# Splitting the leftover-slot transposes of the expert phase by stack, with fewer warm-up matmuls

A Trainium2 kernel in raw Bass, reviewed for correctness before it was run.

## The reference

~~~python
import numpy as np
import jax
import jax.numpy as jnp
def _softmax(x, axis=-1):
    return jax.nn.softmax(x, axis=axis)
def _gelu(x):
    return jax.nn.gelu(x, approximate=True)
def _silu(x):
    return jax.nn.silu(x)
def _sigmoid(x):
    return jax.nn.sigmoid(x)
def _layernorm(x, axis=-1, eps=1e-05):
    m = jnp.mean(x, axis=axis, keepdims=True)
    v = jnp.var(x, axis=axis, keepdims=True)
    return (x - m) / jnp.sqrt(v + eps)
def _scatter_add(tgt, idx, src, axis=0):
    return tgt.at[idx].add(src)
def _segment_sum(src, seg, n):
    return jax.ops.segment_sum(src, seg, n)
kernel_name = 'mk_xattn_ffn_d1_seqx_r8_f7d8eb'
def setup_inputs(seed: int=0):
    np.random.seed(seed)
    _w = jnp.asarray
    def _rec_inputs():
        import jax
        import jax.numpy as jnp
        _rk = jax.random.key(seed)
        x = 4.136e-05 + 0.9999 * jax.random.normal(jax.random.fold_in(_rk, 1), (32, 56, 128), jnp.float32)
        _lenS = 56 - jax.random.randint(jax.random.fold_in(_rk, 7), (32,), 0, max(1, 56 // 4) + 1, jnp.int32)
        _lenS2 = 1500 - jax.random.randint(jax.random.fold_in(_rk, 8), (32,), 0, max(1, 1500 // 4) + 1, jnp.int32)
        _ctx_1024P = jax.random.normal(jax.random.fold_in(_rk, 11), (32, 16, 128), jnp.float32)
        _ctx_1024c = jax.random.dirichlet(jax.random.fold_in(_rk, 511), 0.3 * jnp.ones((16,), jnp.float32), (32, 1500))
        _ctx_1024t = jnp.einsum('bsk,bkd->bsd', _ctx_1024c, _ctx_1024P)
        _ctx_1024t = _ctx_1024t * jax.lax.rsqrt(jnp.mean(jnp.square(_ctx_1024t)) + 1e-12) * 0.953939
        ctx_1024 = 7.22013e-05 + 1.00017 * (_ctx_1024t + 0.3 * jax.random.normal(jax.random.fold_in(_rk, 611), (32, 1500, 128), jnp.float32))
        _validS = jnp.arange(56)[None, :] < _lenS[:, None]
        _validS2 = jnp.arange(1500)[None, :] < _lenS2[:, None]
        _causal = jnp.tril(jnp.ones((56, 56), dtype=bool))
        mask_BxSxS2_bf1 = jnp.ones((32, 56, 1500), dtype=bool)
        return (x, ctx_1024, mask_BxSxS2_bf1)
    x, ctx_1024, mask_BxSxS2_bf1 = _rec_inputs()
    def _L0_xattn_setup():
        import jax, jax.numpy as jnp
        import numpy as np
        B, T, C, H = (4, 256, 128, 16)
        HD = C // H
        key = jax.random.key(seed)
        ks = jax.random.split(key, 8)
        s = 0.02
        return {'k': jax.random.normal(ks[0], (B, T, C), jnp.float32), 'q': jax.random.normal(ks[1], (B, T, C), jnp.float32), 'v': jax.random.normal(ks[2], (B, T, C), jnp.float32), 'mask': jnp.ones((B, T, T), dtype=bool), 'Wk': jax.random.normal(ks[3], (C, C), jnp.float32) * s, 'bk': jnp.zeros((C,), jnp.float32), 'Wq': jax.random.normal(ks[4], (C, C), jnp.float32) * s, 'bq': jnp.zeros((C,), jnp.float32), 'Wv': jax.random.normal(ks[5], (C, C), jnp.float32) * s, 'bv': jnp.zeros((C,), jnp.float32), 'Wo': jax.random.normal(ks[6], (C, C), jnp.float32) * s, 'bo': jnp.zeros((C,), jnp.float32)}
    _L0_xattn_all = _L0_xattn_setup()
    _L0_xattn_in = {k: v for k, v in _L0_xattn_all.items() if k in ('Wk', 'bk', 'Wq', 'bq', 'Wv', 'bv', 'Wo', 'bo')}
    del _L0_xattn_all
    def _L0_ffn_setup():
        import jax, jax.numpy as jnp
        import numpy as np
        D_MODEL = 128
        FF = 512
        E = 8
        TOP_K = 2
        CAP_FACTOR = 1.25
        B, T = (4, 256)
        def _moe_forward(x, gate_w, gate_b, w1, b1, w2, b2):
            Bb, Tt, d = x.shape
            S = Bb * Tt
            C = int(CAP_FACTOR * S / E)
            xf = x.reshape(S, d)
            logits = xf @ gate_w + gate_b
            probs = jax.nn.softmax(logits, axis=1)
            topk_p, topk_i = jax.lax.top_k(probs, TOP_K)
            topk_pn = topk_p / jnp.sum(topk_p, axis=1, keepdims=True)
            rows = jnp.arange(S)
            w_te = jnp.zeros((S, E), xf.dtype).at[rows[:, None], topk_i].set(topk_pn)
            mask = jnp.zeros((S, E), bool).at[rows[:, None], topk_i].set(True)
            rank = jnp.cumsum(mask.astype(jnp.int32), axis=0)
            slot = jnp.where(mask & (rank <= C), rank - 1, C)
            e_grid = jnp.broadcast_to(jnp.arange(E), (S, E))
            t_grid = jnp.broadcast_to(rows[:, None], (S, E))
            buf = jnp.full((E, C + 1), S, jnp.int32).at[e_grid, slot].set(t_grid)
            idx = buf[:, :C]
            valid = idx < S
            x_pad = jnp.concatenate([xf, jnp.zeros((1, d), xf.dtype)], axis=0)
            xin = x_pad[idx]
            h = jax.nn.relu(jnp.einsum('ecd,edh->ech', xin, w1) + b1[:, None, :])
            out = jnp.einsum('ech,ehd->ecd', h, w2) + b2[:, None, :]
            w_pad = jnp.concatenate([w_te, jnp.zeros((1, E), xf.dtype)], axis=0)
            tok_w = w_pad[idx, jnp.arange(E)[:, None]]
            out = out * jnp.where(valid, tok_w, 0.0)[:, :, None]
            final = jnp.zeros((S + 1, d), xf.dtype).at[idx.reshape(-1)].add(out.reshape(-1, d))[:S]
            return final.reshape(Bb, Tt, d)
        key = jax.random.key(seed)
        ks = jax.random.split(key, 7)
        s = 0.02
        return {'x': jax.random.normal(ks[0], (B, T, D_MODEL), jnp.float32), 'gate_w': jax.random.normal(ks[1], (D_MODEL, E), jnp.float32) * s, 'gate_b': jnp.zeros((E,), jnp.float32), 'w1': jax.random.normal(ks[2], (E, D_MODEL, FF), jnp.float32) * s, 'b1': jnp.zeros((E, FF), jnp.float32), 'w2': jax.random.normal(ks[3], (E, FF, D_MODEL), jnp.float32) * s, 'b2': jnp.zeros((E, D_MODEL), jnp.float32)}
    _L0_ffn_all = _L0_ffn_setup()
    _L0_ffn_in = {k: v for k, v in _L0_ffn_all.items() if k in ('gate_w', 'gate_b', 'w1', 'b1', 'w2', 'b2')}
    del _L0_ffn_all
    return {'x': x, 'ctx_1024': ctx_1024, 'mask_BxSxS2_bf1': mask_BxSxS2_bf1, 'L0_xattn_Wk': _L0_xattn_in['Wk'], 'L0_xattn_bk': _L0_xattn_in['bk'], 'L0_xattn_Wq': _L0_xattn_in['Wq'], 'L0_xattn_bq': _L0_xattn_in['bq'], 'L0_xattn_Wv': _L0_xattn_in['Wv'], 'L0_xattn_bv': _L0_xattn_in['bv'], 'L0_xattn_Wo': _L0_xattn_in['Wo'], 'L0_xattn_bo': _L0_xattn_in['bo'], 'L0_ffn_gate_w': _L0_ffn_in['gate_w'], 'L0_ffn_gate_b': _L0_ffn_in['gate_b'], 'L0_ffn_w1': _L0_ffn_in['w1'], 'L0_ffn_b1': _L0_ffn_in['b1'], 'L0_ffn_w2': _L0_ffn_in['w2'], 'L0_ffn_b2': _L0_ffn_in['b2']}
def reference(x, ctx_1024, mask_BxSxS2_bf1, L0_xattn_Wk, L0_xattn_bk, L0_xattn_Wq, L0_xattn_bq, L0_xattn_Wv, L0_xattn_bv, L0_xattn_Wo, L0_xattn_bo, L0_ffn_gate_w, L0_ffn_gate_b, L0_ffn_w1, L0_ffn_b1, L0_ffn_w2, L0_ffn_b2):
    import jax
    import jax.numpy as jnp
    def _L0_xattn_ref(k, q, v, mask, Wk, bk, Wq, bq, Wv, bv, Wo, bo):
        import jax, jax.numpy as jnp
        import numpy as np
        B, T, C, H = (4, 256, 128, 16)
        HD = C // H
        Bn, Tk, Cn = k.shape
        Tq = q.shape[1]
        hd = Cn // H
        kp = (k @ Wk + bk).reshape(Bn, Tk, H, hd).transpose(0, 2, 1, 3)
        qp = (q @ Wq + bq).reshape(Bn, Tq, H, hd).transpose(0, 2, 1, 3)
        vp = (v @ Wv + bv).reshape(Bn, Tk, H, hd).transpose(0, 2, 1, 3)
        att = jnp.einsum('bhqd,bhkd->bhqk', qp, kp) * (1.0 / jnp.sqrt(jnp.float32(hd)))
        causal = jnp.tril(jnp.ones((Tq, Tk), dtype=bool))
        m = causal[None, None, :, :] & mask[:, None, :, :]
        att = jnp.where(m, att, jnp.float32(-1000000000.0))
        att = jax.nn.softmax(att, axis=-1)
        y = jnp.einsum('bhqk,bhkd->bhqd', att, vp)
        y = y.transpose(0, 2, 1, 3).reshape(Bn, Tq, Cn)
        return y @ Wo + bo
    def _L0_ffn_ref(x, gate_w, gate_b, w1, b1, w2, b2):
        import jax, jax.numpy as jnp
        import numpy as np
        D_MODEL = 128
        FF = 512
        E = 8
        TOP_K = 2
        CAP_FACTOR = 1.25
        B, T = (4, 256)
        def _moe_forward(x, gate_w, gate_b, w1, b1, w2, b2):
            Bb, Tt, d = x.shape
            S = Bb * Tt
            C = int(CAP_FACTOR * S / E)
            xf = x.reshape(S, d)
            logits = xf @ gate_w + gate_b
            probs = jax.nn.softmax(logits, axis=1)
            topk_p, topk_i = jax.lax.top_k(probs, TOP_K)
            topk_pn = topk_p / jnp.sum(topk_p, axis=1, keepdims=True)
            rows = jnp.arange(S)
            w_te = jnp.zeros((S, E), xf.dtype).at[rows[:, None], topk_i].set(topk_pn)
            mask = jnp.zeros((S, E), bool).at[rows[:, None], topk_i].set(True)
            rank = jnp.cumsum(mask.astype(jnp.int32), axis=0)
            slot = jnp.where(mask & (rank <= C), rank - 1, C)
            e_grid = jnp.broadcast_to(jnp.arange(E), (S, E))
            t_grid = jnp.broadcast_to(rows[:, None], (S, E))
            buf = jnp.full((E, C + 1), S, jnp.int32).at[e_grid, slot].set(t_grid)
            idx = buf[:, :C]
            valid = idx < S
            x_pad = jnp.concatenate([xf, jnp.zeros((1, d), xf.dtype)], axis=0)
            xin = x_pad[idx]
            h = jax.nn.relu(jnp.einsum('ecd,edh->ech', xin, w1) + b1[:, None, :])
            out = jnp.einsum('ech,ehd->ecd', h, w2) + b2[:, None, :]
            w_pad = jnp.concatenate([w_te, jnp.zeros((1, E), xf.dtype)], axis=0)
            tok_w = w_pad[idx, jnp.arange(E)[:, None]]
            out = out * jnp.where(valid, tok_w, 0.0)[:, :, None]
            final = jnp.zeros((S + 1, d), xf.dtype).at[idx.reshape(-1)].add(out.reshape(-1, d))[:S]
            return final.reshape(Bb, Tt, d)
        return _moe_forward(x, gate_w, gate_b, w1, b1, w2, b2)
    x = x + _L0_xattn_ref(ctx_1024, _layernorm(x, axis=-1), ctx_1024, mask_BxSxS2_bf1, L0_xattn_Wk, L0_xattn_bk, L0_xattn_Wq, L0_xattn_bq, L0_xattn_Wv, L0_xattn_bv, L0_xattn_Wo, L0_xattn_bo)
    x = x + _L0_ffn_ref(_layernorm(x, axis=-1), L0_ffn_gate_w, L0_ffn_gate_b, L0_ffn_w1, L0_ffn_b1, L0_ffn_w2, L0_ffn_b2)
    return x
_drawn_inputs = setup_inputs
def setup_inputs(seed=0):
    import zlib
    import numpy as np
    out = dict(_drawn_inputs(seed))
    spreads = {'L0_xattn_bk': (0.0, 2.0),
     'L0_xattn_bq': (0.0, 2.0),
     'L0_xattn_bv': (0.0, 0.308),
     'L0_xattn_bo': (0.0, 0.1),
     'L0_ffn_gate_b': (0.0, 0.1),
     'L0_ffn_b1': (0.0, 0.495),
     'L0_ffn_b2': (0.0, 0.1)}
    factors = {'L0_xattn_Wk': 8.0, 'L0_xattn_Wq': 8.0}
    for name, (base, spread) in spreads.items():
        noise = np.random.default_rng([zlib.crc32(name.encode()), seed]).standard_normal(out[name].shape)
        drawn = base * np.exp(spread * noise) if base else spread * noise
        out[name] = jnp.asarray(drawn.astype(out[name].dtype))
    for name, factor in factors.items():
        out[name] = (out[name] * factor).astype(out[name].dtype)
    return out
~~~

## The kernel before

This version passed the check below.

Parts that the change does not touch are left out, as marked.

~~~python
from contextlib import ExitStack
import numpy as np
import concourse.bass as bass
from concourse import mybir
B, S, S2, D = 32, 56, 1500, 128
H, HD = 16, 8
E, FF, TOP_K = 8, 512, 2
CAP = int(1.25 * B * S / E)
FULL, REST, STACK = 2, 32, 4
SLOTS = 128 * FULL + REST
STACKS, RESTS = E // STACK, E // STACK + 1
HIDS = STACK + 1
PAD = 64
PAIRS = B // 2
GP = 2
GROUPS = PAIRS // GP
GT = GP * 2 * PAD
UNITS = 2 * PAIRS
KEYS = S + 1
HP = H // 2
SLAB, SLABS = 32, 4
SH = SLAB // HD
VW = 2 * (HD + 1)
FC = FF // 128
WEIGHT, TOKEN, LOWER, MEAN, RSTD = D, D + E, D + E + 1, D + E + 2, D + E + 3
REC = D + E + 4
SINGLE = PAIRS - 4
ROUTED = [(n, 2) for n in range(0, SINGLE, 2)] + [(n, 1) for n in range(SINGLE, PAIRS)]
ROUTE_OF = {first + i: r for r, (first, size) in enumerate(ROUTED) for i in range(size)}
LAST_OF = {first + size - 1: r for r, (first, size) in enumerate(ROUTED)}
RANKS_IN = {6: 0} | {LAST + 4: r for LAST, r in LAST_OF.items() if 1 < LAST < SINGLE}
ZR, ZC = 3, 512
N_DST = TOP_K * PAIRS * 128
FAR = 8192.0
GONE = -1.0e30
CHUNKS = [(n, 4) for n in range(0, PAIRS, 4)]
KQ = 4
KCH = 25
N_KCH = S2 // KQ // KCH
WARM_START, WARM_SCATTER, WARM_LANDING = 11, 5, 6
CB_BEFORE, CB_VALID, CB_CAUSAL, CB_BASE, CB_ONE = 128, 256, 384, 384 + S, 384 + S + GP * E
CB = CB_ONE + 128
WQK_LAST, WQK_HEAD, WQK_EXPERT, WQK_TOKEN = 2 * D + 3, 2 * D + 3 + E, 2 * D + 3 + E + SH, 2 * D + 3 + 2 * E + SH
WQK_ROW, WQK_OWN = WQK_TOKEN + PAIRS, WQK_TOKEN + PAIRS + RESTS
WQK = WQK_OWN + RESTS * STACK
OUT = D + E
WVO_GB, WVO_BO = 2 * D + E, 2 * D + E + GP * E
WVO = WVO_BO + D
WG_GATE, WG_CENTRE, WG_BO = D, D + E, 2 * D + E
WG = WG_BO + 1
SCALE = float(1.0 / np.sqrt(np.float32(HD)))
def bank_order():
    uses = {b: [] for b in "ABCDEFGH"}
    uses["A"] += [("k", 0), ("k", 1), ("gates", 0), ("q", 1), ("mix", 0), ("k", 2), ("q", 2), ("v", 2)]
    uses["B"] += [("kept", 0), ("norm", 1), ("mean", 0), ("v", 0), ("gate_x", 0), ("gate_t", 0), ("y", 0), ("out", 0)]
# ... lines 56 to 72 left out
PLACE = bank_order()
# ... lines 74 to 79 left out
def build(nc, x, x_t, ctx_t, ctx, mask, wqk, wvo, wg, consts_b, w1, b1, w2, b2, out):
    f32, bf16, i32, u8 = mybir.dt.float32, mybir.dt.bfloat16, mybir.dt.int32, mybir.dt.uint8
    ALU, ACT, X = mybir.AluOpType, mybir.ActivationFunctionType, mybir.AxisListType.X
    add, sub, mult = ALU.add, ALU.subtract, ALU.mult
    with ExitStack() as stack:
        def sb(name, shape, dt=f32):
            return stack.enter_context(nc.sbuf_tensor(name, shape, dt))
        def sem(name):
            return stack.enter_context(nc.semaphore(name))
        def dram(name, shape, dt=f32):
            return nc.dram_tensor(name, shape, dt, kind="Internal").ap()
# ... lines 91 to 173 left out
        score_p = stack.enter_context(nc.psum_tensor("score_p", [128, SLABS, 512], f32))
        bank = [score_p[:, i, :] for i in range(SLABS)]
        bank += [stack.enter_context(nc.psum_tensor(f"bank{i}", [128, 512], f32)) for i in range(SLABS, 8)]
        named = dict(zip("EFGH", bank[0:SLABS])) | {b: t[:, :] for b, t in zip("ABCD", bank[4:8])}
        score_v = score_p[:, :, 0:SH * KEYS].rearrange("q i (h k) -> q i h k", k=KEYS)
        x_in = [sem(f"x_in{i}") for i in range(3)]
        ctx_in = [sem(f"ctx_in{i}") for i in range(3)]
        wqk_in, mask_in, wvo_in, wb_in, consts_in, wg_in, xT_in = (
            sem(n) for n in ("wqk_in", "mask_in", "wvo_in", "wb_in", "consts_in", "wg_in", "xT_in"))
        mean_done, slow_dma, slow_step = (
            sem(n) for n in ("mean_done", "slow_dma", "slow_step"))
        slots_cleared, choices_cleared, zeros_done, empties_done = (
            sem(n) for n in ("slots_cleared", "choices_cleared", "zeros_done", "empties_done"))
        passed = {n: sem(f"passed_{n}") for n in ("dve", "pool", "act")}
        const_step, warm_done, one_done, mask_d, mf_d, some_d, bias_done, bias_late, bias_gone, probs_clear, vals_clear = (
            sem(n) for n in ("const_step", "warm_done", "one_done", "mask_d", "mf_d", "some_d", "bias_done", "bias_late", "bias_gone",
                             "probs_clear", "vals_clear"))
        table_in = sem("table_in")
        ident_done, heads_clear, bk_head_done = sem("ident_done"), sem("heads_clear"), sem("bk_head_done")
        flag_step, flag_done, bqs_done = (sem(n) for n in ("flag_step", "flag_done", "bqs_done"))
        gate_clear, gate_w_d, gate_x_d = (sem(n) for n in ("gate_clear", "gate_w_d", "gate_x_d"))
        nb_d, late_step, late_d, den_d, first_d = (sem(n) for n in ("nb_d", "late_step", "late_d", "den_d", "first_d"))
        vals_first, minus_d = sem("vals_first"), sem("minus_d")
        xr_last, sent = sem("xr_last"), sem("sent")
        stat1_d, mv1_d, ve1_d, rs1_d, xn_v, xn_g, xbo_d, keys_first = (
            sem(n) for n in ("stat1_d", "mv1_d", "ve1_d", "rs1_d", "xn_v", "xn_g", "xbo_d", "keys_first"))
        filled = {b: sem(f"filled_{b}") for b in "ABCDEFGH"}
        emptied = {b: sem(f"emptied_{b}") for b in "ABCDEFGH"}
        score_d, max_d, sub_d, rden_d = (sem(n) for n in ("score_d", "max_d", "sub_d", "rden_d"))
        stat2_d, mv2_d, ve2_d, rs2_d = (sem(n) for n in ("stat2_d", "mv2_d", "ve2_d", "rs2_d"))
        logits_d, top_d, top_i_d, onehot_d, ratio_d, weigh_step, weigh_d, taken_d, earlier_d, place, slot_d, token_d, lower_d = (
            sem(n) for n in ("logits_d", "top_d", "top_i_d", "onehot_d", "ratio_d", "weigh_step", "weigh_d", "taken_d", "earlier_d",
                             "place", "slot_d", "token_d", "lower_d"))
        disp_out = sem("disp_out")
        w1_in, w2_in = sem("w1_in"), sem("w2_in")
        xg_in = [sem(f"xg_in{e}") for e in range(E)]
        xgn_d, xrn_d = sem("xgn_d"), sem("xrn_d")
        xgT_d, xgT_ev, up_d, hid_a, hid_v = (sem(n) for n in ("xgT_d", "xgT_ev", "up_d", "hid_a", "hid_v"))
        down_d, b2w_d, upper_d, dst_d, ow_d = (sem(n) for n in ("down_d", "b2w_d", "upper_d", "dst_d", "ow_d"))
        xr_in, xrT_d, xrT_ev, rest_step, rest_set, rest_down_d, rest_ow_d, b2_rest_in = (
            sem(n) for n in ("xr_in", "xrT_d", "xrT_ev", "rest_step", "rest_set", "rest_down_d", "rest_ow_d", "b2_rest_in"))
        comb_out = [sem(f"comb_out{i}") for i in range(2)]
        rest_clear, comb_rest, comb_last = sem("rest_clear"), sem("comb_rest"), sem("comb_last")
# ... lines 217 to 253 left out
        def _(sp):
# ... lines 255 to 270 left out
            sp.dma_start(b2_s[:], b2.partition_broadcast(128).rearrange("p (e d) -> p e d", e=E)).then_inc(wb_in, 16)
            sp.wait_ge(rest_clear, 2)
            for k, c, e in rest_places():
                sp.dma_start(b2_rest[REST * c:REST * (c + 1), k, :], b2[D * e:D * (e + 1)].partition_broadcast(REST))\
                    .then_inc(b2_rest_in, 16)
            sp.dma_start(w1_s[:], w1v).then_inc(w1_in, 16)
            sp.dma_start(w2_s[:], w2v).then_inc(w2_in, 16)
            sp.wait_ge(disp_out, 16 * TOP_K * PAIRS)
            for e in range(E):
                if e == 1:
                    sp.wait_ge(xg_in[0], 16)
                sp.dma_start(xg[:, e], slots_d[SLOTS * e:SLOTS * e + 128 * FULL].rearrange("(t p) r -> p t r", p=128))\
                    .then_inc(xg_in[e], 16)
                if e == 0:
                    sp.dma_start(xr[:, 1], slots_d.rearrange("(k c s) r -> k c s r", c=STACK, s=SLOTS)[1, :, 128 * FULL:])\
                        .then_inc(xr_in, 16)
            sp.wait_ge(comb_out[0], 16 * FULL * 4)
            sp.wait_ge(comb_out[1], 16 * FULL * 3)
            sp.wait_ge(comb_rest, 16 * 2)
            sp.dma_start(chosen[:, 0], choice_v[:, 0]).then_inc(lower_in, 16)
            sp.wait_ge(comb_out[1], 16 * FULL * 4)
            sp.wait_ge(comb_last, 16)
            for c in (0, 2):
                load_upper(sp, c)
            for c in (0, 2):
                store(sp, c)
            sp.wait_ge(out_out, 16 * len(CHUNKS))
            sp.wait_ge(slots_cleared, 16)
            sp.wait_ge(choices_cleared, 16 * TOP_K)
        @block.gpsimd
        def _(pool):
            gp = nc.gpsimd
            gp.memset(ident[:], 0.0).then_inc(const_step, 1)
            gp.memset(minus_half[:], -0.5).then_inc(const_step, 1)
            pool.wait_ge(const_step, 2)
            gp.affine_select(out=ident[:], in_=ident[:], compare_op=ALU.not_equal, fill=1.0, base=0,
                             pattern=[[-1, 128]], channel_multiplier=1).then_inc(ident_done, 1)
            gp.memset(mean[:], 0.0).then_inc(const_step, 1)
# ... lines 309 to 313 left out
            def keep(tiles):
                n = tiles.stop - tiles.start
                gp.tensor_copy(mf[:, tiles, :], m8[:, tiles, :]).then_inc(mf_d, 1)
                pool.wait_ge(mf_d, 1 if tiles.start == 0 else 2)
                gp.tensor_tensor(mc[:, tiles, :], mf[:, tiles, :], causal.unsqueeze(1).broadcast_to([128, n, S]), mult)\
                    .then_inc(mask_d, 1)
# ... lines 320 to 323 left out
            def normalise(t):
# ... lines 325 to 327 left out
                pool.wait_ge(minus_d, t)
                gp.tensor_tensor(nb1[:, pairs], minus1[:, pairs], rs1[:, pairs], mult).then_inc(nb_d, 1)
                pool.wait_ge(nb_d, t)
                hold(pool, passed["pool"])
                for n in range(GP * t, GP * (t + 1)):
                    gp.tensor_scalar(xn[:, n, :], xs[:, n, :], rs1[:, n:n + 1], nb1[:, n:n + 1], mult, add).then_inc(xn_g, 1)
            def means():
                pool.wait_ge(flag_done, 1)
                flag = pool.value_load(all_gone[0:1, 0:1], min_val=0, max_val=1)
                with pool.If(flag > 0):
# ... lines 338 to 352 left out
                    for w in range(KQ):
                        gp.tensor_tensor(mean[:], mean[:], quarter[:, w, :], add).then_inc(slow_step, 1)
                        pool.wait_ge(slow_step, N_KCH * KCH + 2 + w)
                    gp.tensor_scalar(mean[:], mean[:], 1.0 / S2, None, mult).then_inc(slow_step, 1)
                    pool.wait_ge(slow_step, N_KCH * KCH + 2 + KQ)
                pool.sem_inc(mean_done, 1)
            def power2(n):
                pool.wait_ge(mv2_d, n + 1)
                gp.tensor_scalar(ve2[:, n:n + 1], x2[:, n, RSTD:RSTD + 1], 1e-5, None, add).then_inc(ve2_d, 1)
                pool.wait_ge(ve2_d, n + 1)
                gp.tensor_tensor(x2[:, n, RSTD:RSTD + 1], ve2[:, n:n + 1], minus_half[:, 0:1], ALU.pow).then_inc(rs2_d, 1)
            def weigh(r):
                first, size = ROUTED[r]
# ... lines 366 to 368 left out
                pool.wait_ge(first_d, r + 1)
                gp.tensor_tensor(weight[:, 1, tiles], weight[:, 0, tiles], ratio[:, tiles], mult).then_inc(weigh_step, 1)
                pool.wait_ge(weigh_step, 2 * r + 1)
                gp.tensor_tensor(shares[:, :, tiles], onehot[:, :, tiles],
                                 weight[:, :, tiles].unsqueeze(3).broadcast_to([128, TOP_K, size, E]), mult).then_inc(weigh_step, 1)
                pool.wait_ge(weigh_step, 2 * r + 2)
                gp.tensor_tensor(x2[:, tiles, WEIGHT:WEIGHT + E], shares[:, 0, tiles], shares[:, 1, tiles], add).then_inc(weigh_d, 1)
# ... lines 376 to 381 left out
            def scatter(n, k):
# ... lines 383 to 393 left out
                gp.indirect_dma_start(
                    out=slots_d, out_offset=bass.IndirectOffsetOnAxis(ap=slot_i[:, k, n:n + 1], axis=0),
                    in_=x2[:, n, :], in_offset=None, bounds_check=E * SLOTS - 1, oob_is_err=False).then_inc(disp_out, 16)
            def add_bo(t):
                gp.tensor_tensor(x2[:, GP * t:GP * (t + 1), 0:D], xs[:, GP * t:GP * (t + 1), :],
# ... lines 399 to 472 left out
        def _(act):
# ... lines 474 to 479 left out
            act.wait_ge(one_done, 1)
            sc.activation(rows_kept[:], one_row[0:1, 0:1], ACT.Exp).then_inc(table_in, 1)
            def empty_queries(t):
                wait_filled(act, "q", t)
# ... lines 484 to 497 left out
            def empty_norm(t):
                wait_filled(act, "norm", t)
                sc.activation(xnT[t % 2][:], at("norm", t)[:, 0:GT], ACT.Copy).then_inc(emptied_by("norm", t), 1)
            def copy_values(t, bank_part):
                projected = bank_part.rearrange("k (p h two d) -> k p h two d", p=GP, two=2, d=HD)
# ... lines 503 to 527 left out
            def ratios(n):
                act.wait_ge(top_d, n + 1)
                sc.activation(ratio[:, n:n + 1], top[:, n, 0:1], ACT.Exp, bias=top[:, n, 1:2], scale=-1.0).then_inc(ratio_d, 1)
            def dens(r):
                first, size = ROUTED[r]
                act.wait_ge(ratio_d, first + size)
                sc.activation(den[:, first:first + size], ratio[:, first:first + size], ACT.Copy, bias=1.0).then_inc(den_d, 1)
            act.wait_ge(wqk_in, 16)
            act.wait_ge(bk_head_done, 1)
# ... lines 537 to 539 left out
            act.wait_ge(mask_d, 2)
            sc.activation(bias[:, GP:, 0:S], mc[:, GP:, :], ACT.Copy, bias=GONE, scale=-GONE).then_inc(bias_late, 1)
            empty_keys(1)
            empty_norm(1)
            act.wait_ge(gate_clear, 1)
            wait_filled(act, "gates", 0)
            sc.activation(gate_c[:, 0:E], at("gates", 0)[:, 0:E], ACT.Copy).then_inc(emptied_by("gates", 0), 1)
            wait_filled(act, "mean", 0)
            for i in range(3):
                act.wait_ge(ctx_in[i], 16)
            sc.activation(ctxT[:, :, S], at("mean", 0)[:, 0:B], ACT.Copy).then_inc(emptied_by("mean", 0), 1)
            exponential(0)
            empty_queries(1)
# ... lines 553 to 558 left out
            sc.activation(wvo_s[:, 2 * D:2 * D + E], at("gate_w", 0)[:, 0:E], ACT.Copy)
            sc.activation(gate_bo[:], at("gate_w", 0)[:, E:E + 1], ACT.Copy).then_inc(emptied_by("gate_w", 0), 1)
            exponential(1)
            empty_keys(2)
            wait_filled(act, "gate_x", 0)
            wait_emptied(act, "gate_w", 0)
            sc.activation(gate_xT[:], at("gate_x", 0), ACT.Identity, bias=gate_bo[:]).then_inc(emptied_by("gate_x", 0), 1)
            empty_queries(2)
            exponential(2)
# ... lines 568 to 570 left out
            for n in range(4, PAIRS):
# ... lines 572 to 580 left out
                if n % 2 == 0:
                    empty_y(n - 2)
                    if g + 1 < GROUPS:
                        empty_keys(g + 1)
                        empty_norm(g + 1)
                else:
                    if g + 1 < GROUPS:
                        empty_queries(g + 1)
                    empty_y(n - 2)
                    if g + 1 < GROUPS:
                        empty_v(g + 1)
            exponential(PAIRS - 1)
            ratios(PAIRS - 4)
            dens(ROUTE_OF[PAIRS - 4])
            empty_y(PAIRS - 2)
            empty_y(PAIRS - 1)
            for n in range(PAIRS - 3, PAIRS):
                ratios(n)
                dens(ROUTE_OF[n])
            act.wait_ge(wb_in, 32)
            act.wait_ge(disp_out, 16 * TOP_K * PAIRS)
            by_expert = slots_d.rearrange("(k c s) r -> k c s r", c=STACK, s=SLOTS)[:, :, 128 * FULL:]
            act.dma_start(xr[:, 0], by_expert[0]).then_inc(xr_in, 16)
            act.dma_start(xr[0:REST, STACKS], by_expert[STACKS - 1, STACK - 1]).then_inc(xr_last, 16)
            def empty_rest():
                act.wait_ge(xrT_d, 1)
                sc.activation(xgT[:, :, 128 * FULL:SLOTS], bank[6][:, 0:REST * E].rearrange("d (e r) -> d e r", r=REST), ACT.Copy)\
                    .then_inc(xrT_ev, 1)
            def expert(e, i):
                act.wait_ge(xgT_d, e + 1)
                sc.activation(xgT[:, e, 0:128 * FULL], bank[4 + i][:, 0:128 * FULL], ACT.Copy).then_inc(xgT_ev, 1)
                if e == 0:
                    empty_rest()
                for f in (0, 2):
                    act.wait_ge(up_d, FC * e + f + 1)
                    sc.activation(hid[e % HIDS][:, f, :], bank[f][:, 0:SLOTS], ACT.Relu, bias=b1_s[:, e, f:f + 1])\
                        .then_inc(hid_a, 1)
            for e in range(E):
                expert(e, e % 2)
            act.wait_ge(comb_out[1], 16 * FULL * 4)
            act.wait_ge(comb_last, 16)
            for c in (1, 3):
                load_upper(act, c)
            for c in (1, 3):
                store(act, c)
        @block.vector
        def _(dve):
            ve = nc.vector
# ... lines 629 to 632 left out
            def spread(t):
# ... lines 634 to 640 left out
                if t > 0:
                    ve.tensor_scalar(minus1[:, pairs], mv1[:, pairs, 0], -1.0, None, mult).then_inc(minus_d, 1)
            def statistics1(t):
                moments(t)
                spread(t)
            def normalise(t):
                dve.wait_ge(rs1_d, t + 1)
                hold(dve, passed["dve"])
                for n in range(GP * t, GP * (t + 1)):
                    ve.tensor_scalar(xn[:, n, :], xs[:, n, :], mv1[:, n, 0:1], rs1[:, n:n + 1], sub, mult).then_inc(xn_v, 1)
            def any_kept(tiles, step):
                dve.wait_ge(mask_d, step + 1)
# ... lines 653 to 662 left out
            def subtract(n):
# ... lines 664 to 669 left out
                ve.tensor_tensor(probs[p][:].rearrange("q (i h) k -> q i h k", h=SH)[:, :, :, 0:KEYS], score_v,
                                 largest.unsqueeze(3).broadcast_to([128, SLABS, SH, KEYS]), sub).then_inc(sub_d, 1)
            def divide(n):
                p = n % GP
# ... lines 674 to 679 left out
                ve.tensor_tensor(y[:, p, :].rearrange("q (h d) -> q h d", d=HD), heads[:, :, 0:HD],
                                 rden[:, p, :].unsqueeze(2).broadcast_to([128, H, HD]), mult).then_inc(emptied_by("mix", n), 1)
            def residual(n):
                dve.wait_ge(xbo_d, n // GP + 1)
# ... lines 684 to 688 left out
                dve.wait_ge(stat2_d, n + 1)
                ve.bn_aggr(x2[:, n, MEAN:RSTD + 1], stat2[:, n, :]).then_inc(mv2_d, 1)
            def choose(n):
                dve.wait_ge(rs2_d, n + 1)
# ... lines 693 to 709 left out
            def slots(r):
# ... lines 711 to 716 left out
                dve.wait_ge(place, 2 * r + 1)
                ve.scalar_tensor_tensor(slot_e[:, tiles], over[:, tiles], FAR, rank, mult, add).then_inc(emptied_by("rank", r), 1)
                wait_emptied(dve, "rank", r)
                ve.tensor_tensor(slot_k[:, :, tiles], onehot[:, :, tiles],
                                 slot_e[:, tiles].unsqueeze(1).broadcast_to([128, TOP_K, size, E]), mult).then_inc(place, 1)
                dve.wait_ge(place, 2 * r + 2)
                with nc.allow_low_precision(reason="slots are whole numbers, summed in float32"):
# ... lines 724 to 728 left out
            def weigh_late(n):
# ... lines 730 to 737 left out
                hold(dve, passed["dve"])
                ve.tensor_scalar(x2[:, n, WEIGHT:WEIGHT + E], late[:, i, :], weight[:, 0, n:n + 1], None, mult).then_inc(late_d, 1)
            def empty_norm(t):
                wait_filled(dve, "norm", t)
# ... lines 742 to 760 left out
            last.then_inc(vals_clear, 1)
            ve.memset(xr[:, STACKS, :], 0.0).then_inc(rest_clear, 1)
            ve.memset(b2_rest[:, STACKS, :], 0.0).then_inc(rest_clear, 1)
            statistics1(0)
            dve.wait_ge(wqk_in, 16)
            ve.tensor_scalar(bk_head[:], head_of, bk_s, None, mult).then_inc(bk_head_done, 1)
            ve.tensor_scalar(bqs[:], wqk_s[:, 2 * D:2 * D + 1], SCALE, None, mult).then_inc(bqs_done, 1)
            normalise(0)
            moments(1)
            empty_norm(0)
            any_kept(slice(0, GP), 0)
            ve.tensor_scalar(bias[:, 0:GP, 0:S], mc[:, 0:GP, :], -1.0, -GONE, add, mult).then_inc(bias_done, 1)
            dve.wait_ge(some_d, 1)
            ve.tensor_scalar(bias[:, 0:GP, S], some[:, 0:GP], GONE, None, mult).then_inc(bias_done, 1)
            spread(1)
            wait_filled(dve, "q", 0)
            dve.wait_ge(bqs_done, 1)
            hold(dve, passed["dve"])
            ve.tensor_scalar(queries[0][:], at("q", 0)[:, 0:GT], SCALE, bqs[:], mult, add).then_inc(emptied_by("q", 0), 1)
            any_kept(slice(GP, PAIRS), 1)
            dve.wait_ge(some_d, 2)
            ve.tensor_scalar(bias[:, GP:, S], some[:, GP:], GONE, None, mult).then_inc(bias_gone, 1)
            maxima(0)
            flag()
# ... lines 785 to 838 left out
            def set_rest():
                dve.wait_ge(b2_rest_in, 16 * (E + 1))
                dve.wait_ge(xr_last, 16)
                for k in range(RESTS):
                    first = WEIGHT + STACK * min(k, STACKS - 1)
                    ve.tensor_tensor(rest_own[:, k, :], xr[:, k, first:first + STACK], own_expert[:, k, :], mult)\
                        .then_inc(rest_step, 1)
                ve.tensor_tensor(rest_upper[:], xr[:, :, LOWER], row_expert, ALU.is_lt).then_inc(rest_step, 1)
                dve.wait_ge(rest_step, RESTS + 1)
                ve.reduce_sum(rest_w[:], rest_own[:], X).then_inc(rest_step, 1)
                ve.scalar_tensor_tensor(rest_i[:], rest_upper[:], float(PAIRS * 128), xr[:, :, TOKEN], mult, add)\
                    .then_inc(rest_set, 1)
                dve.wait_ge(rest_step, RESTS + 2)
                ve.tensor_tensor(rest_b2w[:], b2_rest[:], rest_w[:].unsqueeze(2).broadcast_to([128, RESTS, D]), mult)\
                    .then_inc(rest_step, 1)
            def normalise_slots(e):
                dve.wait_ge(xg_in[e], 16)
                hold(dve, passed["dve"])
                for t in range(FULL):
                    ve.tensor_scalar(xg[:, e, t, 0:D], xg[:, e, t, 0:D], xg[:, e, t, MEAN:MEAN + 1], xg[:, e, t, RSTD:RSTD + 1],
                                     sub, mult).then_inc(xgn_d, 1)
            def normalise_rests():
                dve.wait_ge(xr_in, 16 * STACKS)
                hold(dve, passed["dve"])
                for k in range(STACKS):
                    ve.tensor_scalar(xr[:, k, 0:D], xr[:, k, 0:D], xr[:, k, MEAN:MEAN + 1], xr[:, k, RSTD:RSTD + 1],
                                     sub, mult).then_inc(xrn_d, 1)
            def weigh_rest(k, rows, done):
                dve.wait_ge(rest_down_d, done)
                dve.wait_ge(rest_step, RESTS + 3)
                ve.scalar_tensor_tensor(rest_ow[rows, k, :], down_rest(k)[rows, :], rest_w[rows, k:k + 1], rest_b2w[rows, k, :],
                                        mult, add).then_inc(rest_ow_d, 1)
            def expert(e, i):
                if e + 1 < E:
                    normalise_slots(e + 1)
                for f in (1, 3):
                    dve.wait_ge(up_d, FC * e + f + 1)
                    ve.tensor_scalar(hid[e % HIDS][:, f, :], bank[f][:, 0:SLOTS], b1_s[:, e, f:f + 1], 0.0, add, ALU.max)\
                        .then_inc(hid_v, 1)
                dve.wait_ge(xg_in[e], 16)
                wait(dve, comb_out[i], 16 * FULL * (e // 2))
                ve.tensor_scalar(upper[:], xg[:, e, :, LOWER], e - 0.5, float(PAIRS * 128), ALU.is_lt, mult)\
                    .then_inc(upper_d, 1)
                dve.wait_ge(upper_d, e + 1)
                ve.tensor_tensor(dst_i[i][:], upper[:], xg[:, e, :, TOKEN], add).then_inc(dst_d, 1)
                wait(dve, ow_d, FULL * e)
                ve.tensor_tensor(b2w[:], b2_s[:, e, :].unsqueeze(1).broadcast_to([128, FULL, D]),
                                 xg[:, e, :, WEIGHT + e].unsqueeze(2).broadcast_to([128, FULL, D]), mult).then_inc(b2w_d, 1)
                dve.wait_ge(b2w_d, e + 1)
                if e == STACK:
                    weigh_rest(0, slice(0, 128), 1)
                if e == E - 1:
                    weigh_rest(1, slice(0, 128 - REST), 2)
                for t in range(FULL):
                    dve.wait_ge(down_d, FULL * e + (t + 1 if e == E - 1 else FULL))
                    ve.scalar_tensor_tensor(ow[i][:, t, :], down(e, t), xg[:, e, t, WEIGHT + e:WEIGHT + e + 1], b2w[:, t, :],
                                            mult, add).then_inc(ow_d, 1)
                if e == E - 1:
                    weigh_rest(2, slice(0, REST), 3)
            normalise_slots(0)
            normalise_rests()
            dve.wait_ge(wb_in, 32)
            for e in range(E):
                expert(e, e % 2)
                if e == 0:
                    set_rest()
            dve.wait_ge(lower_in, 16)
            for c, (n, size) in enumerate(CHUNKS):
                tiles = x2[:, n:n + size, 0:D]
                ve.tensor_tensor(tiles, tiles, chosen[:, 0, n:n + size, :], add).then_inc(lower_add, 1)
            for c, (n, size) in enumerate(CHUNKS):
                dve.wait_ge(upper_in[c], 16)
                dve.wait_ge(lower_add, c + 1)
                tiles = x2[:, n:n + size, 0:D]
                ve.tensor_tensor(tiles, tiles, chosen[:, 1, n:n + size, :], add).then_inc(out_d, 1)
        @block.tensor
        def _(pe):
            mm, tr = nc.tensor.matmul, nc.tensor.transpose
            def take(kind, t):
                b, i = PLACE[kind, t]
                wait(pe, emptied[b], i)
                return named[b]
            def fills(kind, t):
                return filled[PLACE[kind, t][0]]
            def keep_warm(n, to=bank[0]):
                for _ in range(n):
                    mm(to, warm[:, 0:128], warm[:], start=True, stop=True)
# ... lines 926 to 957 left out
            def scores(n):
# ... lines 959 to 972 left out
                if n == 0 or n == 1:
                    wait_emptied(pe, "k" if n else "q", 0)
                elif n % GP == 0:
                    wait_emptied(pe, "k", t)
# ... lines 977 to 999 left out
            def mix(n):
# ... lines 1001 to 1005 left out
                else:
                    wait_emptied(pe, "v", 0 if t == 1 else t)
                to = take("mix", n)
                for hp in range(HP):
# ... lines 1010 to 1014 left out
            def turn_y(n):
                wait_emptied(pe, "mix", n)
                tr(take("y", n)[:, 0:128], y[:, n % GP, :], ident[:]).then_inc(fills("y", n), 1)
            def output(n):
                if n == 0:
# ... lines 1020 to 1078 left out
            pe.wait_ge(mean_done, 1)
            tr(take("mean", 0)[:, 0:B], mean[:], ident[0:B, 0:B]).then_inc(fills("mean", 0), 1)
            transpose_probs(0)
            project_queries(1)
# ... lines 1083 to 1135 left out
            output(PAIRS - 2)
            turn_y(PAIRS - 1)
            output(PAIRS - 1)
            wait_emptied(pe, "v", GROUPS - 1)
            for n in range(PAIRS - 3, PAIRS):
                keep_warm(WARM_SCATTER, named["A"])
                ranks(ROUTE_OF[n])
            def transpose_slots(e, i):
                pe.wait_ge(xgn_d, FULL * (e + 1))
                wait(pe, xgT_ev, e - 1)
                if e == STACK + 2:
                    pe.wait_ge(rest_ow_d, 1)
                for t in range(FULL):
                    last = tr(bank[4 + i][:, 128 * t:128 * (t + 1)], xg[:, e, t, 0:D], ident[:])
                last.then_inc(xgT_d, 1)
            def transpose_rest():
                pe.wait_ge(xrn_d, STACKS)
                for k in range(STACKS):
                    last = tr(bank[6][:, 128 * k:128 * (k + 1)], xr[:, k, 0:D], ident[:])
                last.then_inc(xrT_d, 1)
            def rest(k, experts):
                for f in range(FC):
                    for c, e in enumerate(experts):
                        last = mm(down_rest(k)[REST * c:REST * (c + 1), :], hid[e % HIDS][:, f, 128 * FULL:SLOTS],
                                  w2_s[:, e, f, :], start=(f == 0), stop=(f == FC - 1), skip_group_check=True)
                last.then_inc(rest_down_d, 1)
            def relu_done(e, f):
                pe.wait_ge(hid_v if f % 2 else hid_a, 2 * e + 1 + f // 2)
            def expert(e, i):
                if e == 0:
                    pe.wait_ge(w1_in, 16)
                    pe.wait_ge(xrT_ev, 1)
                pe.wait_ge(xgT_ev, e + 1)
                wait(pe, hid_a, 2 * e)
                wait(pe, hid_v, 2 * e)
                for f in range(FC):
                    mm(bank[f][:, 0:SLOTS], w1_s[:, e, 128 * f:128 * (f + 1)], xgT[:, e, :], start=True, stop=True)\
                        .then_inc(up_d, 1)
                if e + 1 < E:
                    transpose_slots(e + 1, 1 - i)
                if e == STACK:
                    rest(0, range(STACK))
                if e == E - 1:
                    pe.wait_ge(ow_d, FULL * (e - 1))
                    rest(1, range(STACK, E - 1))
                if e == 0:
                    pe.wait_ge(w2_in, 16)
                wait(pe, ow_d, FULL * (e - 1))
                if e < E - 1:
                    for f in range(FC):
                        relu_done(e, f)
                        for t in range(FULL):
                            last = mm(down(e, t), hid[e % HIDS][:, f, 128 * t:128 * (t + 1)], w2_s[:, e, f, :],
                                      start=(f == 0 and t == 0), stop=(f == FC - 1), skip_group_check=True)
                            if f == FC - 1:
                                last.then_inc(down_d, 1)
                else:
                    for t in range(FULL):
                        for f in range(FC):
                            if t == 0:
                                relu_done(e, f)
                            last = mm(down(e, t), hid[e % HIDS][:, f, 128 * t:128 * (t + 1)], w2_s[:, e, f, :],
                                      start=(f == 0), stop=(f == FC - 1))
                        last.then_inc(down_d, 1)
                    pe.wait_ge(rest_ow_d, 2)
                    rest(2, (E - 1,))
            for i in range(TOP_K * 3):
                pe.wait_ge(sent, i + 1)
                keep_warm(WARM_SCATTER, named["A"])
            pe.wait_ge(disp_out, 16 * TOP_K * PAIRS)
            keep_warm(WARM_LANDING)
            transpose_slots(0, 0)
            transpose_rest()
            for e in range(E):
                expert(e, e % 2)
def kernel(x, ctx_1024, mask_BxSxS2_bf1, L0_xattn_Wk, L0_xattn_bk, L0_xattn_Wq, L0_xattn_bq, L0_xattn_Wv,
           L0_xattn_bv, L0_xattn_Wo, L0_xattn_bo, L0_ffn_gate_w, L0_ffn_gate_b, L0_ffn_w1, L0_ffn_b1,
           L0_ffn_w2, L0_ffn_b2):
    import concourse.bacc as bacc
    from concourse.bass_utils import run_bass_kernel_spmd
    def by_pair(a):
        a = np.asarray(a)
        padded = np.zeros((B, PAD, a.shape[2]), a.dtype)
        padded[:, 0:S] = a
        return padded.reshape(PAIRS, 2, PAD, a.shape[2]).transpose(1, 2, 0, 3).reshape(2 * PAD, PAIRS, a.shape[2])
    ctx_1024 = np.asarray(ctx_1024)
    ctx_t = np.zeros((D, B, PAD), ctx_1024.dtype)
    ctx_t[:, :, 0:S] = ctx_1024[:, 0:S].transpose(2, 0, 1)
    p, c = np.arange(128)[:, None], np.arange(128)[None, :]
    row_ok = p % PAD < S
    base = SLOTS * np.arange(E)[None, :]
    wqk = np.concatenate([np.asarray(L0_xattn_Wq), np.asarray(L0_xattn_Wk), np.asarray(L0_xattn_bq)[:, None],
                          np.asarray(L0_xattn_bk)[:, None], np.asarray(L0_xattn_bv)[:, None],
# ... lines 1229 to 1234 left out
    wvo = np.concatenate([np.asarray(L0_xattn_Wv), np.asarray(L0_xattn_Wo), np.zeros((128, E)),
                          np.broadcast_to(np.tile(np.asarray(L0_ffn_gate_b), GP), (128, GP * E)),
# ... lines 1237 to 1239 left out
    consts_b = np.concatenate([p == c, (c > p) & row_ok, (c >= 0) & row_ok, np.arange(S)[None, :] <= p % PAD,
                               np.broadcast_to(np.tile(base, GP), (128, GP * E)), np.ones((128, 128))], 1)\
# ... lines 1242 to 1252 left out
    for name, a in arrays.items():
        a = np.ascontiguousarray(a)
        feed[f"{name}_in"] = a
        ins.append(nc.dram_tensor(f"{name}_in", a.shape, mybir.dt.from_np(a.dtype), kind="ExternalInput").ap())
    out = nc.dram_tensor("out", (128, PAIRS, D), mybir.dt.float32, kind="ExternalOutput").ap()
# ... lines 1258 to 1261 left out
~~~

## The change

The leftover rows of the two expert stacks were loaded, normalised, transposed and evacuated together, so expert 0 waited for rows that only experts 4 to 7 use. This version handles each stack on its own: stack 0 stays ahead of expert 0, while stack 1 gets its own load semaphore `xr_more`, is normalised and transposed during expert 0, is evacuated during expert 1, and is awaited only at expert 4. Its transpose goes to unused columns of bank 5, since bank 6 is needed for the down projection by then. The warm-up counts are cut to match the shorter waits.

~~~diff
--- before.py
+++ after.py
@@ -36,9 +36,9 @@
 CHUNKS = [(n, 4) for n in range(0, PAIRS, 4)]
 KQ = 4
 KCH = 25
 N_KCH = S2 // KQ // KCH
-WARM_START, WARM_SCATTER, WARM_LANDING = 11, 5, 6
+WARM_START, WARM_SCATTER, WARM_LANDING = 11, 4, 5
 CB_BEFORE, CB_VALID, CB_CAUSAL, CB_BASE, CB_ONE = 128, 256, 384, 384 + S, 384 + S + GP * E
 CB = CB_ONE + 128
 WQK_LAST, WQK_HEAD, WQK_EXPERT, WQK_TOKEN = 2 * D + 3, 2 * D + 3 + E, 2 * D + 3 + E + SH, 2 * D + 3 + 2 * E + SH
 WQK_ROW, WQK_OWN = WQK_TOKEN + PAIRS, WQK_TOKEN + PAIRS + RESTS
@@ -193,9 +193,9 @@
         flag_step, flag_done, bqs_done = (sem(n) for n in ("flag_step", "flag_done", "bqs_done"))
         gate_clear, gate_w_d, gate_x_d = (sem(n) for n in ("gate_clear", "gate_w_d", "gate_x_d"))
         nb_d, late_step, late_d, den_d, first_d = (sem(n) for n in ("nb_d", "late_step", "late_d", "den_d", "first_d"))
         vals_first, minus_d = sem("vals_first"), sem("minus_d")
-        xr_last, sent = sem("xr_last"), sem("sent")
+        xr_more, xr_last, sent = sem("xr_more"), sem("xr_last"), sem("sent")
         stat1_d, mv1_d, ve1_d, rs1_d, xn_v, xn_g, xbo_d, keys_first = (
             sem(n) for n in ("stat1_d", "mv1_d", "ve1_d", "rs1_d", "xn_v", "xn_g", "xbo_d", "keys_first"))
         filled = {b: sem(f"filled_{b}") for b in "ABCDEFGH"}
         emptied = {b: sem(f"emptied_{b}") for b in "ABCDEFGH"}
@@ -282,9 +282,9 @@
                 sp.dma_start(xg[:, e], slots_d[SLOTS * e:SLOTS * e + 128 * FULL].rearrange("(t p) r -> p t r", p=128))\
                     .then_inc(xg_in[e], 16)
                 if e == 0:
                     sp.dma_start(xr[:, 1], slots_d.rearrange("(k c s) r -> k c s r", c=STACK, s=SLOTS)[1, :, 128 * FULL:])\
-                        .then_inc(xr_in, 16)
+                        .then_inc(xr_more, 16)
             sp.wait_ge(comb_out[0], 16 * FULL * 4)
             sp.wait_ge(comb_out[1], 16 * FULL * 3)
             sp.wait_ge(comb_rest, 16 * 2)
             sp.dma_start(chosen[:, 0], choice_v[:, 0]).then_inc(lower_in, 16)
@@ -601,17 +601,18 @@
             act.wait_ge(disp_out, 16 * TOP_K * PAIRS)
             by_expert = slots_d.rearrange("(k c s) r -> k c s r", c=STACK, s=SLOTS)[:, :, 128 * FULL:]
             act.dma_start(xr[:, 0], by_expert[0]).then_inc(xr_in, 16)
             act.dma_start(xr[0:REST, STACKS], by_expert[STACKS - 1, STACK - 1]).then_inc(xr_last, 16)
-            def empty_rest():
-                act.wait_ge(xrT_d, 1)
-                sc.activation(xgT[:, :, 128 * FULL:SLOTS], bank[6][:, 0:REST * E].rearrange("d (e r) -> d e r", r=REST), ACT.Copy)\
+            def empty_rest(k):
+                act.wait_ge(xrT_d, k + 1)
+                part = bank[6][:, 0:128] if k == 0 else bank[5][:, 2 * 128:3 * 128]
+                sc.activation(xgT[:, STACK * k:STACK * (k + 1), 128 * FULL:SLOTS], part.rearrange("d (e r) -> d e r", r=REST), ACT.Copy)\
                     .then_inc(xrT_ev, 1)
             def expert(e, i):
                 act.wait_ge(xgT_d, e + 1)
                 sc.activation(xgT[:, e, 0:128 * FULL], bank[4 + i][:, 0:128 * FULL], ACT.Copy).then_inc(xgT_ev, 1)
-                if e == 0:
-                    empty_rest()
+                if e < STACKS:
+                    empty_rest(e)
                 for f in (0, 2):
                     act.wait_ge(up_d, FC * e + f + 1)
                     sc.activation(hid[e % HIDS][:, f, :], bank[f][:, 0:SLOTS], ACT.Relu, bias=b1_s[:, e, f:f + 1])\
                         .then_inc(hid_a, 1)
@@ -856,22 +857,23 @@
                 hold(dve, passed["dve"])
                 for t in range(FULL):
                     ve.tensor_scalar(xg[:, e, t, 0:D], xg[:, e, t, 0:D], xg[:, e, t, MEAN:MEAN + 1], xg[:, e, t, RSTD:RSTD + 1],
                                      sub, mult).then_inc(xgn_d, 1)
-            def normalise_rests():
-                dve.wait_ge(xr_in, 16 * STACKS)
+            def normalise_rest(k):
+                dve.wait_ge(xr_in if k == 0 else xr_more, 16)
                 hold(dve, passed["dve"])
-                for k in range(STACKS):
-                    ve.tensor_scalar(xr[:, k, 0:D], xr[:, k, 0:D], xr[:, k, MEAN:MEAN + 1], xr[:, k, RSTD:RSTD + 1],
-                                     sub, mult).then_inc(xrn_d, 1)
+                ve.tensor_scalar(xr[:, k, 0:D], xr[:, k, 0:D], xr[:, k, MEAN:MEAN + 1], xr[:, k, RSTD:RSTD + 1],
+                                 sub, mult).then_inc(xrn_d, 1)
             def weigh_rest(k, rows, done):
                 dve.wait_ge(rest_down_d, done)
                 dve.wait_ge(rest_step, RESTS + 3)
                 ve.scalar_tensor_tensor(rest_ow[rows, k, :], down_rest(k)[rows, :], rest_w[rows, k:k + 1], rest_b2w[rows, k, :],
                                         mult, add).then_inc(rest_ow_d, 1)
             def expert(e, i):
                 if e + 1 < E:
                     normalise_slots(e + 1)
+                if e == 0:
+                    normalise_rest(1)
                 for f in (1, 3):
                     dve.wait_ge(up_d, FC * e + f + 1)
                     ve.tensor_scalar(hid[e % HIDS][:, f, :], bank[f][:, 0:SLOTS], b1_s[:, e, f:f + 1], 0.0, add, ALU.max)\
                         .then_inc(hid_v, 1)
@@ -895,9 +897,9 @@
                                             mult, add).then_inc(ow_d, 1)
                 if e == E - 1:
                     weigh_rest(2, slice(0, REST), 3)
             normalise_slots(0)
-            normalise_rests()
+            normalise_rest(0)
             dve.wait_ge(wb_in, 32)
             for e in range(E):
                 expert(e, e % 2)
                 if e == 0:
@@ -1147,13 +1149,12 @@
                     pe.wait_ge(rest_ow_d, 1)
                 for t in range(FULL):
                     last = tr(bank[4 + i][:, 128 * t:128 * (t + 1)], xg[:, e, t, 0:D], ident[:])
                 last.then_inc(xgT_d, 1)
-            def transpose_rest():
-                pe.wait_ge(xrn_d, STACKS)
-                for k in range(STACKS):
-                    last = tr(bank[6][:, 128 * k:128 * (k + 1)], xr[:, k, 0:D], ident[:])
-                last.then_inc(xrT_d, 1)
+            def transpose_rest(k):
+                pe.wait_ge(xrn_d, k + 1)
+                part = bank[6][:, 0:128] if k == 0 else bank[5][:, 2 * 128:3 * 128]
+                tr(part, xr[:, k, 0:D], ident[:]).then_inc(xrT_d, 1)
             def rest(k, experts):
                 for f in range(FC):
                     for c, e in enumerate(experts):
                         last = mm(down_rest(k)[REST * c:REST * (c + 1), :], hid[e % HIDS][:, f, 128 * FULL:SLOTS],
@@ -1164,16 +1165,20 @@
             def expert(e, i):
                 if e == 0:
                     pe.wait_ge(w1_in, 16)
                     pe.wait_ge(xrT_ev, 1)
+                if e == STACK:
+                    pe.wait_ge(xrT_ev, 2)
                 pe.wait_ge(xgT_ev, e + 1)
                 wait(pe, hid_a, 2 * e)
                 wait(pe, hid_v, 2 * e)
                 for f in range(FC):
                     mm(bank[f][:, 0:SLOTS], w1_s[:, e, 128 * f:128 * (f + 1)], xgT[:, e, :], start=True, stop=True)\
                         .then_inc(up_d, 1)
                 if e + 1 < E:
                     transpose_slots(e + 1, 1 - i)
+                if e == 0:
+                    transpose_rest(1)
                 if e == STACK:
                     rest(0, range(STACK))
                 if e == E - 1:
                     pe.wait_ge(ow_d, FULL * (e - 1))
@@ -1204,9 +1209,9 @@
                 keep_warm(WARM_SCATTER, named["A"])
             pe.wait_ge(disp_out, 16 * TOP_K * PAIRS)
             keep_warm(WARM_LANDING)
             transpose_slots(0, 0)
-            transpose_rest()
+            transpose_rest(0)
             for e in range(E):
                 expert(e, e % 2)
 def kernel(x, ctx_1024, mask_BxSxS2_bf1, L0_xattn_Wk, L0_xattn_bk, L0_xattn_Wq, L0_xattn_bq, L0_xattn_Wv,
            L0_xattn_bv, L0_xattn_Wo, L0_xattn_bo, L0_ffn_gate_w, L0_ffn_gate_b, L0_ffn_w1, L0_ffn_b1,
~~~

## The check

The check is the build for the chip, then a run in the instruction-level simulator with its race detector on. The run must end, and the outputs must be finite and agree with the reference within bounds. The ways it can end:

A. it passes
B. a data race: two accesses to the same memory (SBUF, PSUM or DRAM) that nothing orders, a PSUM bank conflict among them
C. a semaphore race: a wait that different increments can meet, or an increment or clear that is not ordered with a wait and can change what the wait sees
D. deadlock or hang: instructions wait on each other for ever, whether the build finds the cycle, the simulator stops, or the run times out
E. NaN or inf turns up in an output or on the way
F. wrong values: finite, but they differ from the reference by more than the check allows
G. a read of memory that was never written or still holds another tile's data, or an access out of bounds
H. the build refuses the kernel: no space, an operand or instruction that the hardware rules do not allow, or a check of the builder such as low-precision accumulation
I. the chip stops the program with an error

## The review, before the run

**PSUM bank 5, the riskiest place.** With `i = e % 2`, `transpose_slots(1, 1)` runs inside PE `expert(0, 0)`. It writes `bank[5][:, 0:256]`, and its last transpose raises `xgT_d` to 2. The new `transpose_rest(1)` follows on PE. It waits only for `pe.wait_ge(xrn_d, k + 1)`, that is 2 from DVE, and then writes `bank[5][:, 2 * 128:3 * 128]`.

ACT enters `expert(1, 1)` with `act.wait_ge(xgT_d, e + 1)`, satisfied at 2, and reads `bank[4 + i][:, 0:128 * FULL]`, which is `bank[5][:, 0:256]`. The columns differ (0:256 against 256:384), but the bank and all four quadrants are the same.

Nothing orders the two. The PE write does not wait for `xgT_ev >= 2`, and the ACT read does not wait for `xrT_d >= 2`; that wait stands in `empty_rest(1)`, after the read. The Trainium skill's PSUM page says two engines on one bank and quadrant collide even on disjoint columns, so ordering must go by bank.

The timing does not separate them either. DVE runs `normalise_rest(1)` right after `normalise_slots(1)`, and `xr_more` was issued before the load of `xg[:, 1]`. `xrn_d` should therefore reach 2 at about the time the two slot transposes end. PE then starts the third transpose as ACT is released to copy 256 columns. ACT's earlier relus need only `up_d` 1 and 3, so they need not hold it back long.

The old code avoided this: both rest transposes went to bank 6 before one `xrT_d` increment, and PE waited for `xrT_ev` before going on.

**Bank 5 reuse.** The next PE write is `transpose_slots(3, 1)` in expert 2. PE has by then waited for `xgT_ev >= 3` and `hid_a >= 4`, both raised by ACT after `empty_rest(1)` in its in-order queue. Safe.

**Bank 6.** `transpose_rest(0)` writes columns 0:128 and ACT reads them after `xrT_d >= 1`. PE waits for `xrT_ev >= 1` before any work of expert 0. Safe.

**`xr` loads.** `xr_in` now gets 16 from ACT's DMA and `xr_more` gets 16 from SP's. `dve.wait_ge(xr_in if k == 0 else xr_more, 16)` names one DMA each, which removes the shared count. `set_rest` reads every slice but runs after `expert(0)`, where DVE has passed both waits, and it waits for `xr_last` itself. Safe.

**`xgT` rest columns.** `empty_rest(k)` writes experts 4k to 4k+3, columns 256:288. Experts 0 to 3 follow `xrT_ev >= 1`, and expert 4 adds `pe.wait_ge(xrT_ev, 2)`. ACT's write for experts 4 to 7 is disjoint from what PE reads in experts 1 to 3. Safe.

**Counts.** `xrn_d`, `xrT_d` and `xrT_ev` each reach 2 with one increment per k, in one engine's order. `if e < STACKS` in ACT gives exactly k = 0 and 1.

**Deadlock.** PE at `transpose_rest(1)` needs DVE's `normalise_rest(1)`, which needs only SP's DMA. DVE's relus need `up_d`, raised before that point. ACT's `empty_rest(1)` needs work PE does in expert 0. No cycle.

**Shapes and values.** Each part has 128 columns, which is `STACK * REST`, so the rearrange fits. A transpose with its own start flag in bank 5 disturbs no open accumulation group, because the visible down projections of experts 0 and 1 do not depend on that bank's partial sums. One more semaphore stays below the 256 on the core, of which some are reserved, on the visible count.

**Warm-up.** `WARM_SCATTER` and `WARM_LANDING` only set how many dummy matmuls run. Their banks are rewritten with start flags, and the landing wait on `disp_out` is unchanged.

The least trusted place is the bank 5 destination of `transpose_rest(1)` beside ACT's copy of expert 1. The data would be right if disjoint columns sufficed, so the main way to pass is a detector that ignores banks.

Chances: A 0.17, B 0.75, C 0.01, D 0.02, E 0.01, F 0.01, G 0.01, H 0.01, I 0.01.

Forecast: B

## The result

The version failed with a data race.

~~~text
PsumBankConflict: PSUM bank conflict (core 0): Activation READ(bank5) and the earlier PE WRITE(bank5) both use PSUM bank 5, partitions 0-31, and nothing orders them: the earlier instruction is PE instruction #778 and engine Activation is only synchronized with PE instructions through #777. Two engines may not access one 2048-byte PSUM bank within the same 32-partition quadrant at the same time, reads included and whether or not their bytes overlap (here partitions 0-127 on PE and 0-127 on Activation): the bank is one single-ported RAM per partition and the hardware does not arbitrate. On trn2 the NEFF runs to completion and NRT reports TRAINIUM_NC_ERROR_TYPE_PSUM_COLLISION (NRT_EXEC_COMPLETED_WITH_ERR, code 1004), a colliding read can return corrupted data and a colliding Activation or DVE write is mostly dropped; measured for every pairing of a PE write, an Activation read or write and a DVE read or write in one block, clean across quadrants and across banks. Order the two with a semaphore wait, or put them on different banks. (neuron-cc's scheduler fences such pairs, in a pass concourse does not run; Tile serializes the accesses to each PSUM bank.)
Prior Instruction I-3176 :  PE Matmult wait:S[xrn_d]>=2 out=[dt.float32@bank5_set+256:[[512, 128], [1, 128]]] in=[dt.float32@ident_set:[[128, 128], [1, 128]], dt.float32@xr_set+140:[[420, 128], [1, 128]]] start_tensor_calc=True stop_tensor_calc=True is_transpose=True tile_size=(128, 128) tile_position=(0, 0)  update:S[xrT_d]++1
Current Instruction I-1116 : ACT Activation wait:S[xgT_d]>=2 out=[dt.float32@xgT_set+288:[[2304, 128], [1, 256]]] in=[dt.float32@bank5_set:[[512, 128], [1, 256]], 0, 1, 0] func=ActivationFunctionType.Copy  update:S[xgT_ev]++1
~~~

## The repair

A later version passed the same check. Against the failing version:

~~~diff
--- before.py
+++ after.py
@@ -603,21 +603,23 @@
             act.dma_start(xr[:, 0], by_expert[0]).then_inc(xr_in, 16)
             act.dma_start(xr[0:REST, STACKS], by_expert[STACKS - 1, STACK - 1]).then_inc(xr_last, 16)
             def empty_rest(k):
                 act.wait_ge(xrT_d, k + 1)
                 part = bank[6][:, 0:128] if k == 0 else bank[5][:, 2 * 128:3 * 128]
                 sc.activation(xgT[:, STACK * k:STACK * (k + 1), 128 * FULL:SLOTS], part.rearrange("d (e r) -> d e r", r=REST), ACT.Copy)\
                     .then_inc(xrT_ev, 1)
             def expert(e, i):
                 act.wait_ge(xgT_d, e + 1)
+                if e == 1:
+                    empty_rest(1)
                 sc.activation(xgT[:, e, 0:128 * FULL], bank[4 + i][:, 0:128 * FULL], ACT.Copy).then_inc(xgT_ev, 1)
-                if e < STACKS:
-                    empty_rest(e)
+                if e == 0:
+                    empty_rest(0)
                 for f in (0, 2):
                     act.wait_ge(up_d, FC * e + f + 1)
                     sc.activation(hid[e % HIDS][:, f, :], bank[f][:, 0:SLOTS], ACT.Relu, bias=b1_s[:, e, f:f + 1])\
                         .then_inc(hid_a, 1)
             for e in range(E):
                 expert(e, e % 2)
             act.wait_ge(comb_out[1], 16 * FULL * 4)
             act.wait_ge(comb_last, 16)
             for c in (1, 3):
@@ -1168,22 +1170,22 @@
                     pe.wait_ge(xrT_ev, 1)
                 if e == STACK:
                     pe.wait_ge(xrT_ev, 2)
                 pe.wait_ge(xgT_ev, e + 1)
                 wait(pe, hid_a, 2 * e)
                 wait(pe, hid_v, 2 * e)
                 for f in range(FC):
                     mm(bank[f][:, 0:SLOTS], w1_s[:, e, 128 * f:128 * (f + 1)], xgT[:, e, :], start=True, stop=True)\
                         .then_inc(up_d, 1)
+                if e == 0:
+                    transpose_rest(1)
                 if e + 1 < E:
                     transpose_slots(e + 1, 1 - i)
-                if e == 0:
-                    transpose_rest(1)
                 if e == STACK:
                     rest(0, range(STACK))
                 if e == E - 1:
                     pe.wait_ge(ow_d, FULL * (e - 1))
                     rest(1, range(STACK, E - 1))
                 if e == 0:
                     pe.wait_ge(w2_in, 16)
                 wait(pe, ow_d, FULL * (e - 1))
                 if e < E - 1:
~~~

## Which parts matter

Each of these was run through the same check:

- only the part of the repair at lines 612 to 614 (from `sc.activation(xgT[:, e, 0:128 * FULL], bank[4 + i][:, 0:128 * FULL], A`) of the failing version: passed the check
- only the part of the repair at lines 1177 to 1180 (from `if e + 1 < E:`) of the failing version: passed the check

## Why

**The fault.** The new code places the stack 1 leftover transpose in the same PSUM bank as expert 1's slot transposes, but announces it on a different semaphore from the one that the first reader of that bank waits for.

In PE `expert(0, 0)`, `transpose_slots(e + 1, 1 - i)` is `transpose_slots(1, 1)`. It writes `bank[5]` columns 0:256, and its last transpose raises `xgT_d` to 2. Next comes `transpose_rest(1)`, which waits only for `pe.wait_ge(xrn_d, k + 1)`. It then writes `bank[5][:, 2 * 128:3 * 128]` and raises `xrT_d` to 2.

In ACT `expert(1, 1)`, `act.wait_ge(xgT_d, e + 1)` opens at 2. ACT then copies `bank[4 + i][:, 0:128 * FULL]`, which is bank 5, columns 0:256. Its wait for `xrT_d` stands in `empty_rest(1)`, after that copy. PE does not wait for the copy before the third transpose, so the write and the read are unordered in both directions.

**The message fits by count.**
- The PE instruction waits for `S[xrn_d]>=2` and writes at `bank5_set+256`. It reads `xr_set+140`; `REC` is 128 + 8 + 4 = 140, so this is `xr[:, 1]`.
- The ACT instruction waits for `S[xgT_d]>=2` and writes at `xgT_set+288`. `SLOTS` is 288, so this is expert 1.
- ACT is synchronized with PE through #777 and the conflict is with #778. That fits the last slot transpose, which carries the `xgT_d` increment, followed directly by the leftover transpose.

The columns are disjoint. The conflict is by bank and quadrant, and both instructions span partitions 0 to 127.

**The repair.** It has two parts, and each passed the check alone.
- *The ACT part.* At `e == 1`, `empty_rest(1)` moves ahead of the slot copy, and the later call is limited to `e == 0`. ACT now waits for `xgT_d >= 2` and `xrT_d >= 2` before its first read of bank 5 in the expert phase. All three transposes are finished by then.
- *The PE part.* `transpose_rest(1)` moves ahead of `transpose_slots(1, 1)`. The increment of `xgT_d` to 2 now sits on the last of the three transposes. Matmuls complete in program order, so ACT's existing wait covers the leftover write as well.

Either part is a real cure: it creates the missing order and does not hide the pair from the checker. Either is enough. With the PE part in place, `xgT_d >= 2` already implies `xrT_d >= 2`, so the ACT part adds no further order for this pair.

Each part has a price in waiting. The PE part puts expert 1's slot transposes behind `normalise_rest(1)`; the ACT part puts expert 1's copy behind the leftover transpose and its evacuation. No timing is shown.

**Unrelated lines.** The warm-up counts, the split into `xr_in` and `xr_more`, `normalise_rest(k)`, the two halves of `xgT` and `pe.wait_ge(xrT_ev, 2)` at `e == STACK` stay as they were in the passing versions.

**Not settled.** The runs do not show whether the two accesses overlap in time on a chip, or what values the failing version would have produced. Moving the leftover transpose to another bank is another possible cure; not run. The lines that place `down` and `down_rest` are left out, so no free bank can be named.

## On a chip

Yes, whenever the two accesses overlap in time: the Trainium skill's PSUM page says the hardware neither stalls nor arbitrates a TensorE write against a ScalarE read in one bank and quadrant, even on disjoint columns, that such a run ends with status 1004, and that the colliding read mostly returns wrong data, near the edge of the overlap even without the error being raised. The damaged read would be the copy into `xgT` for expert 1, the input of its up projection. The code's order allows the two to overlap; no run shows whether they do on a chip.

## The review in hindsight

The review was right, and named the exact pair. The deciding step was "Nothing orders the two. The PE write does not wait for `xgT_ev >= 2`, and the ACT read does not wait for `xrT_d >= 2`; that wait stands in `empty_rest(1)`, after the read." It tested the order in both directions, by bank and not by column, and noticed that the wait that would have helped came one instruction too late.

One safe verdict went further than the printed lines. "The next PE write is `transpose_slots(3, 1)` in expert 2" presumes that no down projection of experts 0 and 1 lands in bank 5, and the lines that place `down` are left out. The passing versions keep that reuse, so the verdict did no harm.

## What to carry to other kernels

When a change moves a PSUM output into unused columns of a bank that is already in use, list every access to that bank by another engine, not only the reads of the new columns. Two engines need an order per bank and quadrant, disjoint columns or not. If several writes fill one bank and each signals its own semaphore, check for each write that the reader waits for it before its first access, or that the write waits for the read to finish. Where all the writes are PE matmuls or transposes, which complete in program order, an awaited increment on the last one covers the earlier ones. Check also that the next write to the bank waits for the reader. In this kernel, waiting for both semaphores and putting the awaited increment on the last write each passed the check.
